# A change to a kernel

A Trainium2 kernel in raw Bass. Each change is traced through the code before it is run; then its result is given, and at the end why.

## The inputs

From the reference program:

~~~python
kernel_name = 'mk_cond_resid_d4_seqx_r4_7ab9fc'
~~~

The reference program's inputs, by name, type and shape:

~~~text
x: float32 [4, 512, 512]
cond_2048: float32 [4, 512]
L0_cond_W_ih: float32 [512, 1536]
L0_cond_W_hh: float32 [512, 1536]
L0_cond_b_ih: float32 [1536]
L0_cond_b_hh: float32 [1536]
L1_cond_coupling: float32 [512, 512]
L1_cond_bias: float32 [512]
L2_cond_rms_weight: float32 [512]
L2_cond_Wk: float32 [512, 512]
L2_cond_Wo: float32 [512, 512]
L2_cond_ln_gamma: float32 [512]
L2_cond_ln_beta: float32 [512]
~~~

## The kernel

This version passes the check below. Parts that the changes do not touch are left out, as marked.

~~~python
import math
import concourse.bass as bass
from concourse import mybir
from contextlib import ExitStack
fp32 = mybir.dt.float32
fp16 = mybir.dt.float16
i32 = mybir.dt.int32
ALU = mybir.AluOpType
ACT = mybir.ActivationFunctionType
AX = mybir.AxisListType
B, T, D = 4, 512, 512
P = 128
K = D // P
KB = K * B
G3 = 3 * K
GC = G3 * B
DT, EPS, ALPHA, BETA, CLAMP = 0.01, 0.08, 0.7, 0.8, 20.0
STEP = [DT / 2, DT / 2, DT, DT / 6]
BLOCKS, L2_EPS = 8, 1e-6
BLOCK = T // BLOCKS
def recovery_sums():
# ... lines 22 to 27 left out
    def slope(qs, ps):
        return lin((EPS, qs), (EPS * ALPHA, one), (-EPS * BETA, ps))
# ... lines 30 to 35 left out
    d4 = slope(q[3], p4)
    pn = lin((1, p1), (DT / 6, d1), (DT / 3, d2), (DT / 3, d3), (DT / 6, d4))
    return [lin((-1, p2), (2 / DT, q[0])),
            lin((-1, p3), (1 / DT, q[0])),
# ... lines 40 to 46 stand in the diff
        if isinstance(first, int):
            return first + n
        if n not in known:
            known[n] = eng.snap(first + n)
        return known[n]
    return at
def build(nc, x, cond, W_ih, W_hh, b_ih, b_hh, coupling, fhn_bias, rms_w, Wk, Wo, ln_g, ln_b, out):
    ctx = ExitStack()
    with ctx:
        def sb(name, shape, dt=fp32):
            return ctx.enter_context(nc.sbuf_tensor(name, shape, dt))
        def ps(name, shape, dt=fp32):
            return ctx.enter_context(nc.psum_tensor(name, shape, dt))
        def sem(name):
            return ctx.enter_context(nc.semaphore(name))
        xT_all = sb("xT", [P, T + 2, K, B])
        xT = xT_all[:, 1:T + 1, :, :]
        gi = sb("gi", [P, B, G3, T + 2])
        whh = sb("whh", [P, 2, K, 3 * D], fp16)
        cpl = sb("cpl", [P, 2, K, D], fp16)
        wih = sb("wih", [P, K, 3 * D])
        xrow = sb("xrow", [P, 2, K, D])
        ident = sb("ident", [P, P])
        NS = KB + 2 * G3 + K
        condT = sb("condT", [P, K, B])
        bias3 = sb("bias3", [P, 4, G3])
# ... lines 73 to 76 left out
        scale = sb("scale", [P, 3])
# ... lines 78 to 81 left out
        h = sb("h", [P, KB])
        hpart = sb("hpart", [P, K, 2, B], fp16)
        gates = sb("gates", [P, GC])
        rz = sb("rz", [P, 2 * KB])
# ... lines 86 to 94 stand in the diff
        tpart = sb("tpart", [P, K, 2, B], fp16)
        sq = sb("sq", [P, 4, KB])
        cub = sb("cub", [P, KB])
        qhat = sb("qhat", [P, 4, KB])
# ... lines 99 to 108 left out
        term = sb("term", [P, 4, KB])
        coef = sb("coef", [P, 5, 4, KB])
        konst = sb("konst", [P, 4, KB])
        scol = sb("scol", [P, KB])
# ... lines 113 to 128 stand in the diff
        wih_flat = wih[:, :, :].rearrange("p k n -> p (k n)")
        wk_row = wih_flat[:, 0:K * D].rearrange("p (n d) -> p n d", n=K)
        wo_row = wih_flat[:, K * D:2 * K * D].rearrange("p (n d) -> p n d", n=K)
        x3T = wih_flat[:, 0:2 * D].rearrange("p (a k t) -> p a k t", a=2, k=K)
# ... lines 133 to 137 left out
        def take(at, n):
            return space[:, at * D:(at + n) * D]
# ... lines 140 to 148 left out
        x2s_a = whh[:, 0, :, :].rearrange("p k n -> p (k n)").bitcast(fp32)[:, 0:K * D].rearrange("p (n d) -> p n d", n=K)
        x2s_b = whh[:, 1, :, :].rearrange("p k n -> p (k n)").bitcast(fp32)[:, 0:K * D].rearrange("p (n d) -> p n d", n=K)
        x2s = [x2s_a, x2s_b]
        NB = B * BLOCKS
        blk = wih_flat[:, 9 * D + P:9 * D + 2 * P].rearrange("p (k b n) -> p k b n", k=K, b=B)
        weighted = wih_flat[:, 8 * D:8 * D + K * NB].rearrange("p (k b n) -> p k b n", k=K, b=B)
        att = sb("att", [P, K, B])
        feature = sb("feature", [P, K])
        sumsq = sb("sumsq", [NB, 1])
        dot = sb("dot", [NB, 1])
        root = sb("root", [P, 4])
        newton = sb("newton", [P, 3, 4])
        score = sb("score", [NB, 1])
        srow = sb("srow", [1, 5, B, BLOCKS])
# ... lines 163 to 170 left out
        small_turned = sem("small_turned")
        in_small, in_wih, in_whh, in_c = sem("in_small"), sem("in_wih"), sem("in_whh"), sem("in_c")
        in_x = [sem(f"in_x{i}") for i in range(2)]
# ... lines 174 to 193 stand in the diff
        base_ready = [sem(f"base_ready{s}") for s in range(4)]
        term_ready = [sem(f"term_ready{s}") for s in range(4)]
        sums_ready = [sem(f"sums_ready{s}") for s in range(4)]
        q1raw_ready, q1_ready = sem("q1raw_ready"), sem("q1_ready")
        x1_ready, uscaled_ready, uhat_ready, udrive_ready = sem("x1_ready"), sem("uscaled_ready"), sem("uhat_ready"), sem("udrive_ready")
        phat_ready, psum_p_ready, sums0_ready = sem("phat_ready"), sem("psum_p_ready"), sem("sums0_ready")
        drive0_ready, x2_ready, x1keep_ready = sem("drive0_ready"), sem("x2_ready"), sem("x1keep_ready")
# ... lines 201 to 215 stand in the diff
        block = ctx.enter_context(nc.Block())
        @block.sync
        def _(sp):
# ... lines 219 to 225 left out
            for b in range(2, B):
                sp.wait_ge(turned, K * (b - 1))
                load_x(b)
            sp.wait_ge(turned, B * K)
# ... lines 230 to 233 left out
            sp.wait_ge(gi_mm, B * G3)
# ... lines 235 to 242 left out
        def _(pool):
            pool.memset(ident[:, :], 0.0).then_inc(ident_raw, 1)
            pool.wait_ge(ident_raw, 1)
            pool.affine_select(out=ident[:, :], in_=ident[:, :], compare_op=ALU.not_equal, fill=1.0, base=0,
# ... lines 247 to 253 left out
            pool.memset(ones[:, :], 1.0)
            pool.memset(xT_all[:, T + 1, :, :], 0.0)
            pool.memset(x1keep[:, :], 0.0)
# ... lines 257 to 268 stand in the diff
                                   ALU.add).then_inc(x1_ready, 1)
                pool.wait_ge(x1_ready, v)
                pool.tensor_tensor(uscaled[:, :], x1[:, :], scol[:, :], ALU.mult).then_inc(uscaled_ready, 1)
                pool.wait_ge(uscaled_ready, v)
                pool.tensor_tensor(uhat[:, :], uscaled[:, :], bhat[:, :], ALU.add).then_inc(uhat_ready, 1)
                pool.wait_ge(uhat_ready, v)
                pool.tensor_tensor(udrive[:, 0:3, :], konst[:, 0:3, :],
                                   uhat[:, :].unsqueeze(1).broadcast_to([P, 3, KB]), ALU.add).then_inc(udrive_ready, 1)
            def start_sums(v):
                pool.wait_ge(phat_ready, v)
                pool.tensor_tensor(drive0[:, :], uhat[:, :], phat[:, :], ALU.subtract).then_inc(drive0_ready, 1)
                pool.tensor_tensor(psum_p[:, :, :], coef[:, 0, :, :],
                                   phat[:, :].unsqueeze(1).broadcast_to([P, 4, KB]), ALU.mult).then_inc(psum_p_ready, 1)
                pool.wait_ge(psum_p_ready, v)
                pool.tensor_tensor(sums0[:, :, :], psum_p[:, :, :], udrive[:, :, :], ALU.add).then_inc(sums0_ready, 1)
# ... lines 284 to 295 stand in the diff
                pool.tensor_tensor(term[:, :, :], coef[:, 1, :, :],
                                   qhat[:, 0, :].unsqueeze(1).broadcast_to([P, 4, KB]), ALU.mult).then_inc(term_ready[0], 1)
                pool.wait_ge(sums0_ready, now)
                pool.wait_ge(term_ready[0], now)
                pool.tensor_tensor(sums[:, :, :], sums0[:, :, :], term[:, :, :], ALU.add).then_inc(sums_ready[0], 1)
                for s, lo in ((1, 1), (2, 2), (3, 2)):
                    pool.wait_ge(qhat_ready[s], now)
                    pool.wait_ge(sums_ready[s - 1], now)
                    pool.tensor_tensor(term[:, lo:4, :], coef[:, 1 + s, lo:4, :],
                                       qhat[:, s, :].unsqueeze(1).broadcast_to([P, 4 - lo, KB]),
                                       ALU.mult).then_inc(term_ready[s], 1)
                    pool.wait_ge(term_ready[s], now)
                    pool.tensor_tensor(sums[:, lo:4, :], sums[:, lo:4, :], term[:, lo:4, :],
                                       ALU.add).then_inc(sums_ready[s], 1)
                    if s == 1:
                        pool.wait_ge(x2_ready, now)
                        pool.tensor_tensor(x1keep[:, :], x1[:, :], ones[:, :], ALU.mult).then_inc(x1keep_ready, 1)
# ... lines 313 to 319 stand in the diff
                    step(at, u)
            pool.wait_ge(gi_mm, B * G3)
            pool.memset(onerow[:, :], 1.0)
# ... lines 323 to 326 left out
            for b in range(B):
                for n in range(K):
# ... lines 329 to 332 left out
                    pool.tensor_tensor(x3[:, b % 2, n, :], x3[:, b % 2, n, :], beta_row, ALU.add).then_inc(shifted_ready, 1)
        @block.scalar
        def _(act):
            for src, at, n in ((cond.rearrange("b (k p) -> (b k) p", p=P), 0, KB),
                               (b_ih.rearrange("(n p) -> n p", p=P), KB, G3),
                               (b_hh.rearrange("(n p) -> n p", p=P), KB + G3, G3),
                               (fhn_bias.rearrange("(n p) -> n p", p=P), KB + 2 * G3, K)):
                act.dma_start(small[at:at + n, :], src).then_inc(in_small, 16)
            act.wait_ge(consts_ready, 1)
            for b in range(B):
                if b == 2:
                    act.wait_ge(cpl_ready, 1)
                if b == 3:
                    act.wait_ge(whh_ready, 1)
                for n in range(G3):
                    e = b * G3 + n
                    act.wait_ge(gi_mm, e + 1)
                    act.activation(gi[:, b, n, 0:T], pwork[e % 3][:, :], ACT.Identity,
                                   bias=bias3[:, 2, n:n + 1]).then_inc(gi_done, 1)
            k_gate, k_prod, k_half, k_full, k_sixth = [act.alloc_register(f"act_scale{i}") for i in range(5)]
            for n, r in enumerate((k_gate, k_prod, k_half, k_full, k_sixth)):
                act.reg_load(r, kap[0:1, n:n + 1].bitcast(i32))
# ... lines 355 to 395 stand in the diff
                    step(at, u)
            for k in range(2 * K):
                act.wait_ge(mats_turned, k + 1)
                act.activation(wkT[:, k, :] if k < K else woT[:, k - K, :], bounce[k % 4], ACT.Copy).then_inc(mats_ready, 1)
            for b in range(B):
                for k in range(K):
                    act.activation(spread[:, b, k, :], grid[:, b, :], ACT.Abs, bias=feature[:, k:k + 1]).then_inc(dist_ready, 1)
            act.wait_ge(keys_mm, 1)
            act.activation(scratch[0:NB, :], pwork[0][0:NB, :], ACT.Square, accum_out=sumsq[:, :]).then_inc(sumsq_ready, 1)
            act.wait_ge(var_ready, 1)
            act.activation(root[0:NB, 0:1], newton[0:NB, 0, 0:1], ACT.Sqrt).then_inc(root_ready, 1)
            act.wait_ge(sexp_in, 1)
            act.activation(srow[:, 2, :, :], srow[:, 1, :, :], ACT.Exp).then_inc(sexp_ready, 1)
            act.wait_ge(proj_mm, 1)
            act.activation(proj4, pwork[2][0:B, :], ACT.Copy).then_inc(proj4_ready, 1)
            for b in range(B):
                act.wait_ge(projb_mm, b + 1)
                act.activation(projb[:, b, :], bounce[b], ACT.Copy).then_inc(projb_ready, 1)
            def rows_out(b):
                for n in range(K):
                    e = b * K + n
                    act.wait_ge(x2_turned, e + 1)
                    if b >= 2:
                        act.wait_ge(x3_ready, e - 2 * K + 1)
                    act.activation(x2s[b % 2][:, n, :], bounce[e % 2], ACT.Copy).then_inc(x2s_ready, 1)
# ... lines 421 to 425 left out
            for b in range(B):
                act.wait_ge(rstd_ready, b + 1)
                for n in range(K):
# ... lines 429 to 431 left out
                    act.activation(normed[:, b % 2, n, :], ytile[:, n, :], ACT.Identity, bias=shift[:, b % 2, n:n + 1],
                                   scale=rstd[:, b % 2, n:n + 1]).then_inc(normed_ready, 1)
# ... lines 434 to 436 left out
                for n in range(K):
# ... lines 438 to 441 left out
                    act.activation(x3T[:, e % 2, :, :].rearrange("p k t -> p (k t)"), bounce[2 + e % 2], ACT.Copy).then_inc(x3T_ready, 1)
        @block.vector
        def _(dve):
# ... lines 445 to 449 left out
            def turn_x(b):
                for n in range(K):
                    e = b * K + n
                    dve.wait_ge(turned, e + 1)
                    dve.tensor_copy(xT[:, n * P:(n + 1) * P, :, b].rearrange("p t k -> p k t"),
                                    bounce[e % 4].rearrange("p (k t) -> p k t", k=K)).then_inc(xT_ready, 1)
# ... lines 456 to 461 left out
            dve.tensor_tensor(bias3[:, 2, 0:2 * K], bias3[:, 0, 0:2 * K], bias3[:, 1, 0:2 * K],
                              ALU.add).then_inc(consts_ready, 1)
# ... lines 464 to 467 left out
            dve.tensor_reduce(amax[:, 0:1], w_row, AX.XY, ALU.max, apply_absolute_value=True).then_inc(amax_ready, 1)
            dve.wait_ge(in_c, 16)
            dve.tensor_reduce(amax[:, 1:2], c_row, AX.XY, ALU.max, apply_absolute_value=True).then_inc(amax_ready, 1)
# ... lines 471 to 496 left out
            cT = condT[:, :, :].rearrange("p k b -> p (k b)")
# ... lines 498 to 500 left out
            for k in range(K):
                link(dve.tensor_scalar(whh[:, 0, k, :], w_row[:, k, :], s_w, None, ALU.mult))
                ins = dve.scalar_tensor_tensor(whh[:, 1, k, :], w_row[:, k, :], s_w, whh[:, 0, k, :],
                                               ALU.mult, ALU.subtract)
            ins.then_inc(whh_ready, 1)
            for k in range(K):
                dve.wait_ge(cturned, k + 1)
                link(dve.tensor_scalar(cpl[:, 0, k, :], bounce[k], s_c, None, ALU.mult))
                ins = dve.scalar_tensor_tensor(cpl[:, 1, k, :], bounce[k], s_c, cpl[:, 0, k, :],
                                               ALU.mult, ALU.subtract)
            ins.then_inc(cpl_ready, 1)
            for b in range(1, B):
                turn_x(b)
            dve.wait_ge(xT_ready, B * K)
            dve.tensor_copy(gate_base[:, 2 * KB:3 * KB].rearrange("p (k b) -> p k b", b=B),
                            bias3[:, 3, 2 * K:3 * K].unsqueeze(2).broadcast_to([P, K, B])).then_inc(hn_base_ready, 1)
            dve.wait_ge(hn_base_ready, 1)
            h3 = h[:, :].rearrange("p (k b) -> p k b", b=B)
            def h_high(v):
                dve.tensor_scalar(hpart[:, :, 0, :], h3, s_h, None, ALU.mult).then_inc(h_hi, 1)
            def h_low(v):
# ... lines 522 to 580 stand in the diff
                    dve.wait_ge(drive0_ready, now)
# ... lines 582 to 616 stand in the diff
            with dve.Fori(0, T - 2 * UNROLL + 1, UNROLL) as t:
                at = counts(dve, t)
                for u, s in turns[1:] + [(UNROLL, 0)]:
                    window(at, u, s)
            ahead = counts(dve, T - UNROLL)
            for u, s in turns[1:]:
                window(ahead, u, s)
            dve.wait_ge(q1raw_ready, T)
            dve.tensor_scalar(q1[:, :], q1raw[:, :], CLAMP, -CLAMP, ALU.min, ALU.max).then_inc(q1_ready, 1)
            dve.wait_ge(q1_ready, T + 1)
            dve.wait_ge(x1keep_ready, T)
            dve.tensor_tensor(xT[:, T - 1, :, :].rearrange("p k b -> p (k b)"), x1keep[:, :], q1[:, :],
                              ALU.add).then_inc(x2_ready, 1)
            dve.wait_ge(x2_ready, T + 1)
            for n in range(BLOCKS):
                dve.tensor_reduce(blk[:, :, :, n], xT[:, n * BLOCK:(n + 1) * BLOCK, :, :].rearrange("p t k b -> p k b t"),
                                  AX.X, ALU.add).then_inc(blk_ready, 1)
            made = [0]
            def then(ins):
                made[0] += 1
                ins.then_inc(l2, 1)
                dve.wait_ge(l2, made[0])
            def rsqrt(rows_n, cols, var_done, root_sem, v, out_ap):
                dve.wait_ge(root_sem, v)
                a, r, w = newton[0:rows_n, 0, 0:cols], newton[0:rows_n, 1, 0:cols], newton[0:rows_n, 2, 0:cols]
                then(dve.reciprocal(r, root[0:rows_n, 0:cols]))
                then(dve.tensor_tensor(w, r, r, ALU.mult))
                then(dve.tensor_tensor(w, w, a, ALU.mult))
                then(dve.tensor_scalar(w, w, -0.5, 1.5, ALU.mult, ALU.add))
                then(dve.tensor_tensor(out_ap, r, w, ALU.mult))
            then(dve.tensor_tensor(keyq[0:NB, :], rms_row[0:NB, :], query_row[0:NB, :], ALU.mult))
            dve.wait_ge(sumsq_ready, 1)
            then(dve.tensor_tensor(scratch[0:NB, :], pwork[0][0:NB, :], keyq[0:NB, :], ALU.mult))
            then(dve.tensor_reduce(dot[:, :], scratch[0:NB, :], AX.X, ALU.add))
            dve.tensor_scalar(newton[0:NB, 0, 0:1], sumsq[:, :], 1.0 / D, L2_EPS, ALU.mult, ALU.add).then_inc(var_ready, 1)
# ... lines 652 to 658 stand in the diff
            dve.wait_ge(sexp_ready, 1)
            then(dve.tensor_reduce(smax[:, 1, :], srow[:, 2, :, :], AX.X, ALU.add))
            then(dve.reciprocal(smax[:, 2, :], smax[:, 1, :]))
            dve.tensor_tensor(srow[:, 3, :, :], srow[:, 2, :, :], smax[:, 2, :].unsqueeze(2).broadcast_to([1, B, BLOCKS]),
                              ALU.mult).then_inc(attn_ready, 1)
            dve.wait_ge(attn_mm, 1)
            then(dve.tensor_tensor(weighted[:, :, :, :].rearrange("p k b n -> p k (b n)"),
                                   blk[:, :, :, :].rearrange("p k b n -> p k (b n)"),
                                   pwork[1][:, 0:NB].unsqueeze(1).broadcast_to([P, K, NB]), ALU.mult))
            dve.tensor_reduce(att[:, :, :], weighted[:, :, :, :], AX.X, ALU.add).then_inc(att_ready, 1)
            def turn_to_weights(b):
                for k in range(K):
                    e = b * K + k
                    dve.wait_ge(dist_ready, e + 1)
                    dve.tensor_scalar(spread[:, b, k, :], spread[:, b, k, :], 1.0, 1.0, ALU.min, ALU.subtract).then_inc(spread_ready, 1)
            def moments_of(b):
# ... lines 675 to 678 left out
                for n in range(K):
                    e = b * K + n
                    dve.wait_ge(x2s_ready, e + 1)
                    if b >= 1:
                        dve.wait_ge(normed_ready, e - K + 1)
                    dve.tensor_tensor(ytile[:, n, :], x2s[b % 2][:, n, :], projb[:, b, :], ALU.add).then_inc(y_ready, 1)
                    dve.wait_ge(y_ready, e + 1)
                    then(dve.bn_stats(stats[:, :], ytile[:, n, :]))
                    then(dve.bn_aggr(moments[:, b % 2, n, :], stats[:, :]))
            def scale_of(b):
                dve.tensor_scalar(newton[:, 0, :], moments[:, b % 2, :, 1], L2_EPS, None, ALU.add).then_inc(lnvar_ready, 1)
# ... lines 690 to 697 left out
            for b in range(B):
                for n in range(K):
                    e = b * K + n
                    dve.wait_ge(shifted_ready, e + 1)
                    dve.tensor_tensor(x3[:, b % 2, n, :], x3[:, b % 2, n, :], x2s[b % 2][:, n, :], ALU.add).then_inc(x3_ready, 1)
# ... lines 703 to 705 left out
                for n in range(K):
# ... lines 707 to 709 left out
                    dve.tensor_tensor(normed[:, b % 2, n, :], x3[:, b % 2, n, :], pwork[e % 2][:, :],
                                      ALU.subtract).then_inc(final_ready, 1)
        @block.tensor
        def _(pe):
            pe.wait_ge(ident_ready, 1)
            def turn_x(b):
                pe.wait_ge(in_x[b % 2], 16 * (b // 2 + 1))
                for n in range(K):
# ... lines 718 to 722 left out
                    for k in range(K):
                        mm = pe.transpose(bounce[e % 4][:, k * P:(k + 1) * P], xrow[:, b % 2, n, k * P:(k + 1) * P],
                                          ident[:, :])
                    mm.then_inc(turned, 1)
            def inputs_of_gates(b):
                pe.wait_ge(xT_ready, K * (b + 1))
                for n in range(G3):
                    e = b * G3 + n
                    if e >= 3:
                        pe.wait_ge(gi_done, e - 2)
                    for k in range(K):
                        mm = pe.matmul(pwork[e % 3][:, :], wih[:, k, n * P:(n + 1) * P], xT[:, 0:T, k, b],
                                       start=(k == 0), stop=(k == K - 1))
                    mm.then_inc(gi_mm, 1)
            pe.wait_ge(in_small, 64)
            pe.transpose(pwork[0][:, 0:NS], small, ident[0:NS, 0:NS]).then_inc(small_turned, 1)
# ... lines 739 to 743 left out
            for k in range(K):
                pe.wait_ge(xT_ready, k + 1)
                for n in range(K):
                    mm = pe.transpose(bounce[k][:, n * P:(n + 1) * P], c_row[:, n, k * P:(k + 1) * P], ident[:, :])
                mm.then_inc(cturned, 1)
# ... lines 749 to 786 stand in the diff
                    step(at, u)
# ... lines 788 to 794 stand in the diff
                    row = wk_row if k < K else wo_row
                    mm = pe.transpose(bounce[k % 4][:, n * P:(n + 1) * P], row[:, n, (k % K) * P:(k % K + 1) * P], ident[:, :])
                mm.then_inc(mats_turned, 1)
            pe.wait_ge(blk_ready, BLOCKS)
            pe.wait_ge(mats_ready, 2 * K)
            for k in range(K):
                mm = pe.matmul(pwork[0][0:NB, :], blk[:, k, :, :].rearrange("p b n -> p (b n)"), wkT[:, k, :],
# ... lines 802 to 808 stand in the diff
                      start=True, stop=True).then_inc(attn_mm, 1)
            pe.wait_ge(att_ready, 1)
            for k in range(K):
                mm = pe.matmul(pwork[2][0:B, :], att[:, k, :], woT[:, k, :], start=(k == 0), stop=(k == K - 1))
            mm.then_inc(proj_mm, 1)
            pe.wait_ge(proj4_ready, 1)
            for b in range(B):
                pe.matmul(bounce[b], pick[:, b, :], proj4, start=True, stop=True).then_inc(projb_mm, 1)
            def turn_x2(b):
                for n in range(K):
# ... lines 819 to 821 left out
                    else:
                        pe.wait_ge(x2s_ready, e - 1)
                    for k in range(K):
                        mm = pe.transpose(bounce[e % 2][:, k * P:(k + 1) * P], xT[:, n * P:(n + 1) * P, k, b], ident[:, :])
                    mm.then_inc(x2_turned, 1)
            turn_x2(0)
            for b in range(B):
                if b + 1 < B:
                    turn_x2(b + 1)
                for n in range(K):
# ... lines 832 to 835 left out
                    for k in range(K):
                        mm = pe.transpose(bounce[2 + e % 2][:, k * P:(k + 1) * P], x3[:, b % 2, n, k * P:(k + 1) * P], ident[:, :])
                    mm.then_inc(x3_turned, 1)
# ... lines 839 to 841 left out
                    pe.wait_ge(spread_ready, K * (b + 1))
                    for k in range(K):
                        mm = pe.matmul(pwork[e % 2][:, :], x3T[:, e % 2, k, :], spread[:, b, k, :],
                                       start=(k == 0), stop=(k == K - 1))
                    mm.then_inc(sample_mm, 1)
# ... lines 847 to 867 left out
~~~

## The check

Each version is built for the chip and then run in the instruction-level simulator with its race detector on. The run must end, and the outputs must be finite and agree with the reference within bounds. A version can fail by a data race, a semaphore race, a deadlock, NaN or inf, wrong values, a read of memory that it has not written, or a refusal by the build. The simulator fills memory that was never written with NaN and refuses most reads of bytes that still belong to an earlier tile. The race detector takes semaphore waits and drains, with what follows from them, as order. Queue order serves between TensorE's matmuls and transposes, except in the row-tile case below; on another engine it does not order a compute instruction's write after an earlier compute instruction's read, whatever the distance. It also counts as data races, when nothing orders them, two engines on one PSUM bank and 32-partition quadrant, reads included; two matmuls from different row tiles of one tiling mode into one bank and quadrant; and two Pool instructions in which different Q7 cores both read or both write the same 16 partitions, the cores being counted from each operand's start partition. A wait on an engine's compute instruction covers its earlier compute instructions. Most reads of SBUF or PSUM bytes last written under another tensor's name are refused, padding included.

## Change 1, to the kernel above

~~~diff
--- before.py
+++ after.py
@@ -40,7 +40,10 @@
             lin((-1, p4), (-2 / DT, q[0]), (2 / DT, q[1]), (4 / DT, q[2]), (2 / DT, q[3])),
             pn]
 UNROLL = 4
-GATE_TILES = [range(0, 3), range(3, 8), range(8, G3), range(0)]
+HALVES = 2
+HK, HC = K // HALVES, KB // HALVES
+GATE_ORDER = list(range(2 * K, 3 * K)) + list(range(0, 2 * K))
+GATES_AFTER = [range(0, K), range(K, 2 * K), range(2 * K, G3), range(0)]
 def counts(eng, first):
     known = {}
     def at(n):
@@ -86,9 +89,8 @@
         gated = sb("gated", [P, KB])
         narg = sb("narg", [P, KB])
         cand = sb("cand", [P, KB])
-        omz = sb("omz", [P, KB])
-        zh = sb("zh", [P, KB])
-        wn = sb("wn", [P, KB])
+        hdiff = sb("hdiff", [P, KB])
+        zdiff = sb("zdiff", [P, KB])
         q1raw = sb("q1raw", [P, KB])
         q1 = sb("q1", [P, KB])
         tfull = sb("tfull", [P, KB])
@@ -113,16 +115,20 @@
         bhat = sb("bhat", [P, KB])
         clampc = sb("clampc", [P, 2])
         ones = sb("ones", [P, KB])
-        pstage = ps("pstage", [P, 1024])
-        pgate = ps("pgate", [P, 1024])
-        pq = ps("pq", [P, 512])
-        pwork = [ps(f"pwork{i}", [P, 512]) for i in range(3)]
-        stage3 = pstage[:, :].rearrange("p (s c) -> p s c", c=256)
-        gate3 = pgate[:, :].rearrange("p (s c) -> p s c", c=256)
-        stage_base = pstage[:, 512:512 + KB]
-        gate_base = pgate[:, 512:512 + GC]
-        qt = pq[:, 0:KB]
-        bounce = [pstage[:, 0:512], pstage[:, 512:1024], pgate[:, 0:512], pgate[:, 512:1024]]
+        bank = 512
+        psum = ps("psum", [P, 8 * bank])
+        def triple(first, stride):
+            return psum[:, first:first + 3 * stride].rearrange("p (s c) -> p s c", c=stride)
+        half = bank // 2
+        stage_base = psum[:, bank:bank + KB]
+        stage3 = [triple(0, half), triple(bank + HC, bank - HC)]
+        stage_out = [stage3[0][:, 0:2, :], stage3[1][:, 1:3, :]]
+        gate_base = psum[:, 4 * bank:4 * bank + GC]
+        gate3 = [triple(3 * bank, half), triple(4 * bank + 2 * KB, bank - 2 * KB)]
+        gate_out = [gate3[0][:, 0:2, :], gate3[1][:, 1:3, :]]
+        qt = psum[:, 6 * bank:8 * bank].rearrange("p (a c) -> p a c", c=bank)[:, :, 0:HC]
+        banks = [psum[:, i * bank:(i + 1) * bank] for i in range(8)]
+        bounce, pwork, pscore = banks[0:4], banks[5:8], banks[4]
         small = gi[0:NS, 1, 0, 0:P]
         c_row = gi[:, 2, :, :].rearrange("p n t -> p (n t)")[:, 0:K * D].rearrange("p (n k) -> p n k", n=K)
         w_row = gi[:, 3, :, :].rearrange("p n t -> p (n t)")[:, 0:K * 3 * D].rearrange("p (k n) -> p k n", k=K)
@@ -174,20 +180,21 @@
         ident_ready, ident_raw = sem("ident_ready"), sem("ident_raw")
         amax_ready, amax_all, setup = sem("amax_ready"), sem("amax_all"), sem("setup")
         consts_ready = sem("consts_ready")
-        turned, turned_used = sem("turned"), sem("turned_used")
-        cturned, cturned_used = sem("cturned"), sem("cturned_used")
+        turned = sem("turned")
+        cturned = sem("cturned")
         gi_mm, gi_done = sem("gi_mm"), sem("gi_done")
-        hi_ready, whh_ready = sem("hi_ready"), sem("whh_ready")
+        whh_ready = sem("whh_ready")
         xT_ready, cpl_ready, tanh0_ready = sem("xT_ready"), sem("cpl_ready"), sem("tanh0_ready")
-        pool_setup = sem("pool_setup")
         clear_ready = sem("clear_ready")
-        h_parts, gate_mm, gibase_ready, gate_sum = sem("h_parts"), sem("gate_mm"), sem("gibase_ready"), sem("gate_sum")
-        rz_ready, gated_ready, narg_ready, cand_ready = sem("rz_ready"), sem("gated_ready"), sem("narg_ready"), sem("cand_ready")
-        omz_ready, zh_ready, wn_ready, h_ready, h_hi = sem("omz_ready"), sem("zh_ready"), sem("wn_ready"), sem("h_ready"), sem("h_hi")
-        t_parts = [sem(f"t_parts{s}") for s in range(4)]
-        stage_mm = [sem(f"stage_mm{s}") for s in range(4)]
-        stage_sum = [sem(f"stage_sum{s}") for s in range(4)]
-        tanh_ready = [sem(f"tanh_ready{s}") for s in range(4)]
+        h_parts, gibase_ready = sem("h_parts"), sem("gibase_ready")
+        nr_mm, z_mm, nr_sum, z_sum = sem("nr_mm"), sem("z_mm"), sem("nr_sum"), sem("z_sum")
+        r_ready, z_ready, gated_ready, narg_ready = sem("r_ready"), sem("z_ready"), sem("gated_ready"), sem("narg_ready")
+        cand_ready, hdiff_ready, zdiff_ready = sem("cand_ready"), sem("hdiff_ready"), sem("zdiff_ready")
+        h_ready, h_hi = sem("h_ready"), sem("h_hi")
+        t_parts = [[sem(f"t_parts{s}{a}") for a in "ab"] for s in range(4)]
+        stage_mm = [[sem(f"stage_mm{s}{a}") for a in "ab"] for s in range(4)]
+        stage_sum = [[sem(f"stage_sum{s}{a}") for a in "ab"] for s in range(4)]
+        tanh_ready = [[sem(f"tanh_ready{s}{a}") for a in "ab"] for s in range(4)]
         sq_ready = [sem(f"sq_ready{s}") for s in range(4)]
         qhat_ready = [sem(f"qhat_ready{s}") for s in range(4)]
         cub_ready = [sem(f"cub_ready{s}") for s in range(4)]
@@ -201,15 +208,15 @@
         out_sem = [sem(f"out_sem{i}") for i in range(2 * K)]
         in_mats, in_rows = sem("in_mats"), sem("in_rows")
         feature_ready, pick_ready = sem("feature_ready"), sem("pick_ready")
-        grid_ready, dist_ready, spread_ready = sem("grid_ready"), sem("dist_ready"), sem("spread_ready")
+        dist_ready, spread_ready = sem("dist_ready"), sem("spread_ready")
         mats_turned, mats_ready = sem("mats_turned"), sem("mats_ready")
-        blk_ready, keys_mm, sumsq_ready, dot_ready = sem("blk_ready"), sem("keys_mm"), sem("sumsq_ready"), sem("dot_ready")
+        blk_ready, keys_mm, sumsq_ready = sem("blk_ready"), sem("keys_mm"), sem("sumsq_ready")
         score_ready, srow_mm, sexp_in, sexp_ready = sem("score_ready"), sem("srow_mm"), sem("sexp_in"), sem("sexp_ready")
         attn_ready, attn_mm, att_ready = sem("attn_ready"), sem("attn_mm"), sem("att_ready")
         proj_mm, proj4_ready, projb_mm, projb_ready = sem("proj_mm"), sem("proj4_ready"), sem("projb_mm"), sem("projb_ready")
         var_ready, root_ready = sem("var_ready"), sem("root_ready")
         l2 = sem("l2")
-        x2_turned, x2s_ready, y_ready, moments_ready = sem("x2_turned"), sem("x2s_ready"), sem("y_ready"), sem("moments_ready")
+        x2_turned, x2s_ready, y_ready = sem("x2_turned"), sem("x2s_ready"), sem("y_ready")
         lnvar_ready, lnroot_ready, rstd_ready = sem("lnvar_ready"), sem("lnroot_ready"), sem("rstd_ready")
         normed_ready, scaled_ready, shifted_ready, x3_ready = sem("normed_ready"), sem("scaled_ready"), sem("shifted_ready"), sem("x3_ready")
         x3_turned, x3T_ready, sample_mm, final_ready = sem("x3_turned"), sem("x3T_ready"), sem("sample_mm"), sem("final_ready")
@@ -257,12 +264,6 @@
             pool.wait_ge(amax_ready, 3)
             pool.partition_all_reduce(amaxa[:, :], amax[:, :], P, bass.bass_isa.ReduceOp.max).then_inc(amax_all, 1)
             pool.wait_ge(phat_ready, 1)
-            def keep_state(v, i=None):
-                pool.wait_ge(rz_ready, v)
-                pool.tensor_tensor(omz[:, :], ones[:, :], rz[:, KB:2 * KB], ALU.subtract).then_inc(omz_ready, 1)
-                if not isinstance(v, int) or v > 1:
-                    pool.wait_ge(h_ready, v - 1)
-                pool.tensor_tensor(zh[:, :], rz[:, KB:2 * KB], h[:, :], ALU.mult).then_inc(zh_ready, 1)
             def next_drive(v, t_next):
                 pool.wait_ge(h_ready, v)
                 pool.tensor_tensor(x1[:, :], xT_all[:, t_next + 1, :, :].rearrange("p k b -> p (k b)"), h[:, :],
@@ -284,12 +285,10 @@
             pool.wait_ge(whh_ready, 1)
             pool.wait_ge(cpl_ready, 1)
             pool.memset(gi[:, :, :, T:T + 2], 0.0).then_inc(clear_ready, 1)
-            keep_state(1)
             next_drive(1, 0)
-            keep_state(2)
             start_sums(1)
             def step(at, u):
-                now, tail, gru = at(u + 1), at(u + 2), at(u + 3)
+                now, tail = at(u + 1), at(u + 2)
                 pool.wait_ge(q1_ready, now)
                 pool.tensor_tensor(qhat[:, 0, :], q1[:, :], scol[:, :], ALU.mult).then_inc(qhat_ready[0], 1)
                 pool.wait_ge(qhat_ready[0], now)
@@ -313,7 +312,6 @@
                         pool.wait_ge(x1keep_ready, now)
                         next_drive(tail, now)
                 start_sums(tail)
-                keep_state(gru)
             with pool.Fori(0, T - UNROLL + 1, UNROLL) as t:
                 at = counts(pool, t)
                 for u in range(UNROLL):
@@ -355,41 +353,53 @@
             k_stage = [k_half, k_half, k_full, k_sixth]
             def gate_input(v, g, read):
                 if read is not None:
-                    act.wait_ge(gate_sum, read)
-                act.activation(gate_base[:, 0:2 * KB].rearrange("p (n b) -> p n b", b=B),
+                    act.wait_ge(z_sum, read)
+                act.activation(gate_base[:, KB:3 * KB].rearrange("p (n b) -> p n b", b=B),
                                gi[:, :, 0:2 * K, g].rearrange("p b n -> p n b"), ACT.Copy,
                                scale=k_prod).then_inc(gibase_ready, 1)
-            def sigmoids(v):
-                act.wait_ge(gate_sum, v)
-                act.activation(rz[:, :], gates[:, 0:2 * KB], ACT.Sigmoid, scale=k_gate).then_inc(rz_ready, 1)
+            def sigmoid_r(v):
+                act.wait_ge(nr_sum, v)
+                act.activation(rz[:, 0:KB], gates[:, KB:2 * KB], ACT.Sigmoid, scale=k_gate).then_inc(r_ready, 1)
+            def sigmoid_z(v):
+                act.wait_ge(z_sum, v)
+                act.activation(rz[:, KB:2 * KB], gates[:, 2 * KB:3 * KB], ACT.Sigmoid, scale=k_gate).then_inc(z_ready, 1)
             def candidate(v):
                 act.wait_ge(narg_ready, v)
                 act.activation(cand[:, :], narg[:, :], ACT.Tanh).then_inc(cand_ready, 1)
             act.wait_ge(clear_ready, 1)
             act.wait_ge(hn_base_ready, 1)
-            gate_input(1, 0, None)
-            sigmoids(1)
-            candidate(1)
-            gate_input(2, 1, 1)
-            sigmoids(2)
-            candidate(2)
-            act.activation(tpart[:, :, 0, :], condT[:, :, :], ACT.Tanh)
-            act.activation(tfull[:, :], condT[:, :, :].rearrange("p k b -> p (k b)"), ACT.Tanh).then_inc(tanh0_ready, 1)
+            for v in (1, 2):
+                gate_input(v, v - 1, v - 1 if v > 1 else None)
+                sigmoid_r(v)
+                candidate(v)
+                sigmoid_z(v)
+            first = condT[:, :, :].rearrange("p k b -> p (k b)")
+            for a in range(HALVES):
+                act.activation(tpart[:, a * HK:(a + 1) * HK, 0, :], condT[:, a * HK:(a + 1) * HK, :], ACT.Tanh)
+                act.activation(tfull[:, a * HC:(a + 1) * HC], first[:, a * HC:(a + 1) * HC], ACT.Tanh).then_inc(tanh0_ready, 1)
             def step(at, u):
                 now, tail, gru = at(u + 1), at(u + 2), at(u + 3)
                 gate_input(gru, tail, tail)
                 for s in range(4):
-                    act.wait_ge(stage_sum[s], now)
-                    act.activation(tpart[:, :, 0, :], qt.rearrange("p (k b) -> p k b", b=B), ACT.Tanh, scale=k_stage[s])
-                    act.activation(tfull[:, :], qt, ACT.Tanh, scale=k_stage[s]).then_inc(tanh_ready[s], 1)
+                    for a in range(HALVES):
+                        act.wait_ge(stage_sum[s][a], now)
+                        act.activation(tpart[:, a * HK:(a + 1) * HK, 0, :], qt[:, a, :].rearrange("p (k b) -> p k b", b=B),
+                                       ACT.Tanh, scale=k_stage[s])
+                        act.activation(tfull[:, a * HC:(a + 1) * HC], qt[:, a, :], ACT.Tanh,
+                                       scale=k_stage[s]).then_inc(tanh_ready[s][a], 1)
                     if s < 3:
-                        act.activation(sq[:, s + 1, :], qt, ACT.Square, scale=k_stage[s]).then_inc(sq_ready[s + 1], 1)
-                        act.activation(qhat[:, s + 1, :], qt, ACT.Copy, scale=STEP[s]).then_inc(qhat_ready[s + 1], 1)
+                        act.activation(sq[:, s + 1, :].rearrange("p (a c) -> p a c", a=HALVES), qt, ACT.Square,
+                                       scale=k_stage[s]).then_inc(sq_ready[s + 1], 1)
+                        act.activation(qhat[:, s + 1, :].rearrange("p (a c) -> p a c", a=HALVES), qt, ACT.Copy,
+                                       scale=STEP[s]).then_inc(qhat_ready[s + 1], 1)
                     else:
-                        act.activation(q1raw[:, :], qt, ACT.Copy, scale=k_stage[s]).then_inc(q1raw_ready, 1)
+                        act.activation(q1raw[:, :].rearrange("p (a c) -> p a c", a=HALVES), qt, ACT.Copy,
+                                       scale=k_stage[s]).then_inc(q1raw_ready, 1)
+                    if s == 1:
+                        sigmoid_r(gru)
                     if s == 2:
-                        sigmoids(gru)
-                candidate(gru)
+                        candidate(gru)
+                        sigmoid_z(gru)
             with act.Fori(0, T - UNROLL + 1, UNROLL) as t:
                 at = counts(act, t)
                 for u in range(UNROLL):
@@ -522,59 +532,72 @@
                 dve.wait_ge(h_hi, v)
                 dve.scalar_tensor_tensor(hpart[:, :, 1, :], h3, s_h, hpart[:, :, 0, :],
                                          ALU.mult, ALU.subtract).then_inc(h_parts, 1)
-            def sum_gates(v):
+            def sum_nr(v):
                 dve.wait_ge(gibase_ready, v)
-                dve.wait_ge(gate_mm, v)
-                dve.tensor_reduce(gates[:, :], pgate[:, :].rearrange("p (s c) -> p c s", c=256)[:, 0:GC, 0:3],
-                                  AX.X, ALU.add).then_inc(gate_sum, 1)
+                dve.wait_ge(nr_mm, v)
+                dve.tensor_reduce(gates[:, 0:2 * KB], gate3[0].rearrange("p s c -> p c s")[:, 0:2 * KB, :],
+                                  AX.X, ALU.add).then_inc(nr_sum, 1)
+            def sum_z(v):
+                dve.wait_ge(z_mm, v)
+                dve.tensor_reduce(gates[:, 2 * KB:3 * KB], gate3[1].rearrange("p s c -> p c s")[:, 0:KB, :],
+                                  AX.X, ALU.add).then_inc(z_sum, 1)
             def reset(v):
-                dve.wait_ge(rz_ready, v)
-                dve.tensor_tensor(gated[:, :], gates[:, 2 * KB:3 * KB], rz[:, 0:KB], ALU.mult).then_inc(gated_ready, 1)
+                dve.wait_ge(r_ready, v)
+                dve.tensor_tensor(gated[:, :], gates[:, 0:KB], rz[:, 0:KB], ALU.mult).then_inc(gated_ready, 1)
             def argument(v, g):
                 dve.wait_ge(gated_ready, v)
                 dve.scalar_tensor_tensor(narg[:, :].rearrange("p (k b) -> p k b", b=B),
                                          gated[:, :].rearrange("p (k b) -> p k b", b=B), kap[:, 0:1],
                                          gi[:, :, 2 * K:3 * K, g].rearrange("p b n -> p n b"),
                                          ALU.mult, ALU.add).then_inc(narg_ready, 1)
-            def weigh_new(v):
-                dve.wait_ge(omz_ready, v)
+            def difference(v):
                 dve.wait_ge(cand_ready, v)
-                dve.tensor_tensor(wn[:, :], omz[:, :], cand[:, :], ALU.mult).then_inc(wn_ready, 1)
-            def new_h(v):
-                dve.wait_ge(zh_ready, v)
-                dve.wait_ge(wn_ready, v)
-                dve.tensor_tensor(h[:, :], wn[:, :], zh[:, :], ALU.add).then_inc(h_ready, 1)
+                dve.tensor_tensor(hdiff[:, :], h[:, :], cand[:, :], ALU.subtract).then_inc(hdiff_ready, 1)
+            def weigh(v):
+                dve.wait_ge(hdiff_ready, v)
+                dve.wait_ge(z_ready, v)
+                dve.tensor_tensor(zdiff[:, :], rz[:, KB:2 * KB], hdiff[:, :], ALU.mult).then_inc(zdiff_ready, 1)
+            def new_h(v, read):
+                if read is not None:
+                    dve.wait_ge(x1_ready, read)
+                dve.wait_ge(zdiff_ready, v)
+                dve.tensor_tensor(h[:, :], zdiff[:, :], cand[:, :], ALU.add).then_inc(h_ready, 1)
             dve.wait_ge(in_rows, 80)
             for c1, c2, o1, o2 in ((1.0, 0.5, ALU.add, ALU.mult), (D - 1.0, 0.0, ALU.mult, ALU.max), (D - 1.0, None, ALU.min, None)):
                 ins = (dve.tensor_scalar(grid, grid, c1, c2, o1, o2) if o2 else dve.tensor_scalar(grid, grid, c1, None, o1))
                 link(ins)
-            h_high(1)
-            h_low(1)
-            sum_gates(1)
-            reset(1)
-            argument(1, 0)
-            weigh_new(1)
-            new_h(1)
-            dve.wait_ge(h_ready, 1)
-            h_high(2)
-            h_low(2)
-            sum_gates(2)
-            reset(2)
-            argument(2, 1)
-            def split_tanh(s, v, ready):
-                dve.wait_ge(ready, v)
-                dve.scalar_tensor_tensor(tpart[:, :, 1, :], tfull[:, :].rearrange("p (k b) -> p k b", b=B), 1.0,
-                                         tpart[:, :, 0, :], ALU.mult, ALU.subtract).then_inc(t_parts[s], 1)
-            split_tanh(0, 1, tanh0_ready)
+            for v in (1, 2):
+                h_high(v)
+                h_low(v)
+                sum_nr(v)
+                reset(v)
+                argument(v, v - 1)
+                difference(v)
+                sum_z(v)
+                weigh(v)
+                new_h(v, v - 1 if v > 1 else None)
+                dve.wait_ge(h_ready, v)
+            h_high(3)
+            h_low(3)
+            def split_tanh(s, a, v, ready, n):
+                dve.wait_ge(ready, n)
+                dve.scalar_tensor_tensor(tpart[:, a * HK:(a + 1) * HK, 1, :],
+                                         tfull[:, a * HC:(a + 1) * HC].rearrange("p (k b) -> p k b", b=B), 1.0,
+                                         tpart[:, a * HK:(a + 1) * HK, 0, :], ALU.mult, ALU.subtract).then_inc(t_parts[s][a], 1)
+            for a in range(HALVES):
+                split_tanh(0, a, 1, tanh0_ready, a + 1)
             def window(at, u, s, first=False):
                 now, tail, gru = at(u + 1), at(u + 2), at(u + 3)
                 if s == 0:
                     if not first:
                         dve.wait_ge(q1raw_ready, at(u))
                         dve.tensor_scalar(q1[:, :], q1raw[:, :], CLAMP, -CLAMP, ALU.min, ALU.max).then_inc(q1_ready, 1)
+                        dve.wait_ge(h_ready, tail)
+                        h_high(gru)
                         dve.wait_ge(q1_ready, now)
                     dve.tensor_tensor(sq[:, 0, :], q1[:, :], q1[:, :], ALU.mult).then_inc(sq_ready[0], 1)
-                    weigh_new(tail)
+                    if not first:
+                        h_low(gru)
                     dve.wait_ge(sq_ready[0], now)
                     dve.scalar_tensor_tensor(cub[:, :], sq[:, 0, :], -3.0 * (1 + 1 / STEP[0]), q1[:, :],
                                              ALU.add, ALU.mult).then_inc(cub_ready[0], 1)
@@ -582,35 +605,42 @@
                     dve.wait_ge(cub_ready[0], now)
                     dve.scalar_tensor_tensor(stage_base, cub[:, :], negc3[:, :], drive0[:, :],
                                              ALU.mult, ALU.add).then_inc(base_ready[0], 1)
-                    new_h(tail)
-                    dve.wait_ge(h_ready, tail)
-                    h_high(gru)
-                    h_low(gru)
                 else:
                     dve.wait_ge(sq_ready[s], now)
                     dve.wait_ge(qhat_ready[s], now)
-                    dve.scalar_tensor_tensor(cub[:, :], sq[:, s, :], -3.0, qt,
+                    dve.scalar_tensor_tensor(cub[:, :].rearrange("p (a c) -> p a c", a=HALVES),
+                                             sq[:, s, :].rearrange("p (a c) -> p a c", a=HALVES), -3.0, qt,
                                              ALU.add, ALU.mult).then_inc(cub_ready[s], 1)
                     if s == 3:
-                        sum_gates(gru)
+                        difference(gru)
                     dve.wait_ge(sums_ready[s if s == 3 else s - 1], now)
                     dve.wait_ge(cub_ready[s], now)
                     dve.scalar_tensor_tensor(stage_base, cub[:, :], -STEP[s - 1] / 3, sums[:, s - 1, :],
                                              ALU.mult, ALU.add).then_inc(base_ready[s], 1)
+                    if s == 2:
+                        sum_nr(gru)
                 if s == 3:
                     dve.tensor_scalar(phat[:, :], sums[:, 3, :], clampc[:, 0:1], clampc[:, 1:2],
                                       ALU.min, ALU.max).then_inc(phat_ready, 1)
+                    sum_z(gru)
                 dve.wait_ge(base_ready[s], now)
-                dve.wait_ge(stage_mm[s], now)
-                dve.tensor_reduce(qt, pstage[:, :].rearrange("p (s c) -> p c s", c=256)[:, 0:KB, 0:3],
-                                  AX.X, ALU.add).then_inc(stage_sum[s], 1)
+                for a in range(HALVES):
+                    dve.wait_ge(stage_mm[s][a], now)
+                    dve.tensor_reduce(qt[:, a, :], stage3[a].rearrange("p s c -> p c s")[:, 0:HC, :],
+                                      AX.X, ALU.add).then_inc(stage_sum[s][a], 1)
                 if s == 0:
                     dve.tensor_tensor(xT_all[:, at(u), :, :].rearrange("p k b -> p (k b)"), x1keep[:, :], q1[:, :],
                                       ALU.add).then_inc(x2_ready, 1)
+                if s == 2:
+                    reset(gru)
                 if s == 3:
-                    reset(gru)
+                    weigh(gru)
+                split_tanh((s + 1) % 4, 0, now, tanh_ready[s][0], now)
+                if s == 2:
                     argument(gru, tail)
-                split_tanh((s + 1) % 4, now, tanh_ready[s])
+                if s == 3:
+                    new_h(gru, tail)
+                split_tanh((s + 1) % 4, 1, now, tanh_ready[s][1], now)
             ahead = counts(dve, 0)
             window(ahead, 0, 0, first=True)
             turns = [(u, s) for u in range(UNROLL) for s in range(4)]
@@ -652,7 +682,7 @@
             rsqrt(NB, 1, None, root_ready, 1, newton[0:NB, 1, 1:2])
             dve.tensor_tensor(score[:, :], dot[:, :], newton[0:NB, 1, 1:2], ALU.mult).then_inc(score_ready, 1)
             dve.wait_ge(srow_mm, 1)
-            then(dve.tensor_copy(srow[:, 0, :, :].rearrange("p b n -> p (b n)"), pq[0:1, 0:NB]))
+            then(dve.tensor_copy(srow[:, 0, :, :].rearrange("p b n -> p (b n)"), pscore[0:1, 0:NB]))
             then(dve.tensor_reduce(smax[:, 0, :], srow[:, 0, :, :], AX.X, ALU.max))
             dve.tensor_tensor(srow[:, 1, :, :], srow[:, 0, :, :], smax[:, 0, :].unsqueeze(2).broadcast_to([1, B, BLOCKS]),
                               ALU.subtract).then_inc(sexp_in, 1)
@@ -749,38 +779,48 @@
             for b in range(1, B):
                 turn_x(b)
                 inputs_of_gates(b)
-            def gates_mm(n):
+            def gates_mm(c):
+                n = GATE_ORDER[c]
+                part, col, last = (0, c * B, 2 * K - 1) if c < 2 * K else (1, (c - 2 * K) * B, G3 - 1)
                 for k in range(K):
                     for w in range(2):
-                        mm = pe.matmul(gate3[:, 0:2, n * B:(n + 1) * B], whh[:, w, k, n * P:(n + 1) * P],
-                                       hpart[:, k, :, :], start=(n == 0 and k == 0 and w == 0),
-                                       stop=(n == G3 - 1 and k == K - 1 and w == 1), skip_group_check=True)
+                        mm = pe.matmul(gate_out[part][:, :, col:col + B], whh[:, w, k, n * P:(n + 1) * P],
+                                       hpart[:, k, :, :], start=(col == 0 and k == 0 and w == 0),
+                                       stop=(c == last and k == K - 1 and w == 1), skip_group_check=True)
+                if c == 2 * K - 1:
+                    mm.then_inc(nr_mm, 1)
+                if c == G3 - 1:
+                    mm.then_inc(z_mm, 1)
+            pe.wait_ge(whh_ready, 1)
+            pe.wait_ge(gi_done, B * G3)
+            for v in (1, 2):
+                pe.wait_ge(h_parts, v)
+                for c in range(G3):
+                    gates_mm(c)
+            def stage_products(a, k):
+                for n in range(HK):
+                    for w in range(2):
+                        mm = pe.matmul(stage_out[a][:, :, n * B:(n + 1) * B],
+                                       cpl[:, w, k, (a * HK + n) * P:(a * HK + n + 1) * P],
+                                       tpart[:, k, :, :], start=(n == 0 and k == 0 and w == 0),
+                                       stop=(n == HK - 1 and k == K - 1 and w == 1), skip_group_check=True)
                 return mm
-            def gates_all(v):
-                pe.wait_ge(h_parts, v)
-                for n in range(G3):
-                    mm = gates_mm(n)
-                mm.then_inc(gate_mm, 1)
-            pe.wait_ge(whh_ready, 1)
-            gates_all(1)
-            gates_all(2)
             def step(at, u):
                 now, gru = at(u + 1), at(u + 3)
                 for s in range(4):
-                    pe.wait_ge(t_parts[s], now)
-                    for n in range(K):
-                        for k in range(K):
-                            for w in range(2):
-                                mm = pe.matmul(stage3[:, 0:2, n * B:(n + 1) * B], cpl[:, w, k, n * P:(n + 1) * P],
-                                               tpart[:, k, :, :], start=(n == 0 and k == 0 and w == 0),
-                                               stop=(n == K - 1 and k == K - 1 and w == 1), skip_group_check=True)
-                    mm.then_inc(stage_mm[s], 1)
+                    pe.wait_ge(t_parts[s][0], now)
+                    for a in range(HALVES):
+                        for k in range(HK):
+                            stage_products(a, k)
+                    pe.wait_ge(t_parts[s][1], now)
+                    for a in range(HALVES):
+                        for k in range(HK, K):
+                            mm = stage_products(a, k)
+                        mm.then_inc(stage_mm[s][a], 1)
                     if s == 0:
                         pe.wait_ge(h_parts, gru)
-                    for n in GATE_TILES[s]:
-                        mm = gates_mm(n)
-                    if s == 2:
-                        mm.then_inc(gate_mm, 1)
+                    for c in GATES_AFTER[s]:
+                        gates_mm(c)
             with pe.Fori(0, T - UNROLL + 1, UNROLL) as t:
                 at = counts(pe, t)
                 for u in range(UNROLL):
@@ -788,7 +828,7 @@
             pe.wait_ge(in_mats, 32)
             for k in range(2 * K):
                 if k == 0:
-                    pe.wait_ge(stage_sum[3], T)
+                    pe.wait_ge(stage_sum[3][1], T)
                 if k >= 4:
                     pe.wait_ge(mats_ready, k - 3)
                 for n in range(K):
@@ -802,7 +842,7 @@
                                start=(k == 0), stop=(k == K - 1))
             mm.then_inc(keys_mm, 1)
             pe.wait_ge(score_ready, 1)
-            pe.matmul(pq[0:1, 0:NB], score[:, :], ident[0:NB, 0:NB], start=True, stop=True).then_inc(srow_mm, 1)
+            pe.matmul(pscore[0:1, 0:NB], score[:, :], ident[0:NB, 0:NB], start=True, stop=True).then_inc(srow_mm, 1)
             pe.wait_ge(pick_ready, 2)
             pe.wait_ge(attn_ready, 1)
             pe.matmul(pwork[1][:, 0:NB], onerow[:, :], srow[:, 3, :, :].rearrange("p b n -> p (b n)"),
~~~

### Trace

1. The diff, in order.
- Constants: `GATE_TILES` gives way to `HALVES`, `HK=2`, `HC=8`, `GATE_ORDER`, `GATES_AFTER`.
- Buffers: `omz`, `zh`, `wn` go; `hdiff`, `zdiff` come.
- PSUM: one tensor `psum` of 8 banks replaces `pstage`, `pgate`, `pq`, `pwork`; `stage_base`, `stage3`, `gate_base`, `gate3`, `qt`, `bounce`, `pwork`, `pscore` are views.
- Semaphores: gate sums split into `nr_*` and `z_*`; stage semaphores split by half.
- Pool: `keep_state` goes.
- Scalar: `gate_input` moves to columns `KB:3*KB`; the sigmoids split; tanh goes by half.
- Vector: `sum_nr`, `sum_z`, `difference`, `weigh`, new `new_h`; reductions by half.
- Tensor: gate order n, r, z; stage products by half; score goes to `pscore`.

2. Stage geometry, with KB=16 and bank=512 fp32 columns. `stage3[0]=triple(0,256)` starts at 0, 256, 512. Its first two rows are in bank 0, and the third is base columns 512..519. `stage3[1]=triple(520,504)` starts at 520, 1024, 1528; the last two are in bank 2, and 1528..1535 ends exactly with the bank. Base columns 520..527 complete `stage_base`. Each matmul output stays in one bank, as the Trainium skill's PSUM page requires.

3. Gate geometry. `gate_base` is 2048..2095 in bank 4. `gate3[0]=triple(1536,256)` starts at 1536, 1792, 2048, so its outputs are in bank 3. `gate3[1]=triple(2080,480)` starts at 2080, 2560, 3040, so its outputs are in bank 5, and 3040..3055 fits. `qt` is 3072..3079 and 3584..3591, banks 6 and 7. The tensor takes 16 KiB per partition, all of PSUM, and no other PSUM tensor remains in the printed lines.

4. Gate order. `GATE_ORDER` is 8,9,10,11,0,...,7. For c=0, n=8 goes to part 0, column 0; c=4 (n=0, r) goes to column 16; c=8 (n=4, z) goes to part 1, column 0. So base columns 0..15 belong to n, 16..31 to r, 32..47 to z. The readers agree: `reset` takes `gates[:, 0:KB]` as n, `sigmoid_r` takes `KB:2*KB`, `sigmoid_z` takes `2*KB:3*KB`.

5. Who writes each base column before `sum_nr(1)`? `gate_input` writes `gate_base[:, KB:3 * KB]`, which is 2064..2095. The hidden bias of n is written by a line the diff leaves alone: `dve.tensor_copy(gate_base[:, 2 * KB:3 * KB]...`, from `bias3[:, 3, 2 * K:3 * K]`. That is 2080..2095, now the z columns. After `act.wait_ge(hn_base_ready, 1)`, `gate_input(1, 0, None)` overwrites them with the z input.

6. Does anything write 2048..2063, the n base? `gates_mm` writes only banks 3 and 5. `bounce` is banks 0 to 3 and `pwork` banks 5 to 7, so the setup transposes and the input products never touch bank 4. `pscore` is bank 4, but its matmul runs after the recurrence. In the old layout `gate_base` lay inside `bounce[3]`; that cover is gone too. No printed line writes these columns. Omitted lines cannot be seen; the dedicated bias copy is printed and points elsewhere.

7. First trip: `h_high(1)`, `h_low(1)`, then the PE fills banks 3 and 5. `sum_nr(1)` passes `gibase_ready>=1` and `nr_mm>=1`, then reduces `gate3[0].rearrange("p s c -> p c s")[:, 0:2 * KB, :]`. For c=0..15 the third term is at 2048..2063, never written. The simulator holds NaN there. `gates[:, 0:KB]` would become NaN, then `gated`, `narg`, `cand` and `h`. This is met on the very first gate sum, on every schedule.

8. Did the gate products meet unread transposes in bank 3? The PE waits `gi_done` at B*G3 = 48 and `h_parts>=1`. `h_high(1)` is issued after `dve.wait_ge(xT_ready, B * K)`, so the reads of `bounce[3]` are over. The 48 also covers Scalar's reads of banks 5 to 7.

9. Is `qt` read by two engines at once? Vector's `cub` reads both halves only after `qhat_ready[s]`, Scalar's last read of that stage. At s=0 `q1raw_ready` stands before the next reductions. Within a stage Scalar reads bank 6 after `stage_sum[s][0]` while Vector writes bank 7, different banks. Square and Copy come behind the wait for half 1.

10. Can Scalar overwrite `tpart` half 0 while the PE still reads it? The PE issues k=0,1 for both halves, then k=2,3 for half 0, then `stage_mm[s][0]`. Matmuls complete in program order, as the skill's TensorE page says, so half 0 of `tpart` has no reader left when Scalar gets `stage_sum[s][0]`. Half 1 is rewritten after `stage_mm[s][1]`.

11. Gate buffers in a middle trip, gru=v. `h_high(v)` rewrites `hpart` after `sum_z(v-1)` waited for `z_mm`. `gate_input(v)` waits for `z_sum>=v-1`, which covers both bank-4 reads. Scalar rewrites `cand` after `narg_ready>=v`, later on Vector than `new_h(v-1)` and its `h_ready` wait. `new_h(v, v-1)` waits for `x1_ready`, Pool's read of the old `h`. None of these opens.

12. Waits in a cycle? In step 0 the PE needs `h_parts` 3, which the prologue supplies by `h_high(3)` and `h_low(3)`. In later steps window 0 issues them before its `stage_mm[0]` wait, after `h_ready>=tail` from the previous s=3. Scalar's `sigmoid_r(gru)` after stage 1 needs `sum_nr(gru)`, issued in window 2 before that window's reductions but after `sq_ready[2]`, `qhat_ready[2]`, which Scalar raises before it blocks. It closes.

13. Weighing: the one fault found is certain and early. The n bias still goes to `2*KB:3*KB`, so `sum_nr(1)` would read 16 columns of bank 4 that nothing has written. NaN on the way is the consequence; the read of unwritten PSUM is the forecast first failure.

Verdict before the run: it reads memory that it has not written, or goes out of bounds (chance of passing: 4 in 100).

### Result

The version read memory that it had not written, or went out of bounds.

~~~text
RuntimeError: Attempt to read data for psum tensor psum (id: 1) accessed memory that's partially uninitialized
~~~

## Why change 1 failed

Another version passed the same check. Against the failing version:

~~~diff
--- before.py
+++ after.py
@@ -522,7 +522,7 @@
             for b in range(1, B):
                 turn_x(b)
             dve.wait_ge(xT_ready, B * K)
-            dve.tensor_copy(gate_base[:, 2 * KB:3 * KB].rearrange("p (k b) -> p k b", b=B),
+            dve.tensor_copy(gate_base[:, 0:KB].rearrange("p (k b) -> p k b", b=B),
                             bias3[:, 3, 2 * K:3 * K].unsqueeze(2).broadcast_to([P, K, B])).then_inc(hn_base_ready, 1)
             dve.wait_ge(hn_base_ready, 1)
             h3 = h[:, :].rearrange("p (k b) -> p k b", b=B)
~~~

The change reorders the gate columns to n, r, z. `gate_input` now writes `gate_base[:, KB:3 * KB]`, columns 2064 to 2095 of `psum`. The untouched Vector copy of the candidate's hidden bias still writes `gate_base[:, 2 * KB:3 * KB]`, 2080 to 2095, which Scalar overwrites with z inputs after `hn_base_ready`.

The third row of `gate3[0]` starts at 2048. `sum_nr(1)` reduces 32 columns of it, 2048 to 2079, and no printed line writes 2048 to 2063 before that. This fits "partially uninitialized" on tensor `psum`. The message names neither instruction nor columns, so `sum_nr(1)` as the reader is likely, not shown.

In the passing kernel the order was r, z, n: `gate_input` wrote `0:2 * KB` and the copy filled the rest.

The repair's `gate_base[:, 0:KB]` puts the bias where `gates[:, 0:KB]` is read as n. That cures the fault, since the bias now reaches the sum.

The deciding rule is the check's: a version can fail by a read of memory that it has not written. A chip would be harmed too (not run): the Trainium skill's PSUM page says nothing resets PSUM data within a process, so leftover contents would enter every step in place of the bias.

The trace in hindsight. The forecast was right, and by the real cause. Steps 5 to 7 decided it: the copy to 2080..2095, the overwrite by `gate_input`, and the unwritten 2048..2063 under `sum_nr(1)`. Recounted, the row starts (1536, 1792, 2048; 2080, 2560, 3040; 3072, 3584) and the 48 of `gi_done` hold.

Step 6 rested on left-out lines for the absence of another writer. The refusal shows unwritten columns in `psum`, and the one-line repair that passes settles that doubt. The trace named no second fault.

To carry over. When a change permutes the column blocks of a shared accumulator, list every writer of its base, one-time setup copies outside the diff included, and match their ranges against each reader's columns before the first reduction.
